# A change to a kernel

A Trainium2 kernel in raw Bass. Each change is traced through the code before it is run; then its result is given, and at the end why.

## The inputs

From the reference program:

~~~python
kernel_name = 'mk_vit_tower_cls_d1_tok_img256_r4_7a7680'
~~~

The reference program's inputs, by name, type and shape:

~~~text
x: float32 [8, 64, 64, 64]
cls_tok: float32 [1, 1, 64]
L0_tok_conv1_w: float32 [16, 64]
L0_tok_conv1_b: float32 [16]
L0_tok_bn_gamma: float32 [16]
L0_tok_bn_beta: float32 [16]
L0_tok_bn_mean: float32 [16]
L0_tok_bn_var: float32 [16]
L0_tok_conv2_w: float32 [9, 16]
L0_tok_conv2_b: float32 [9]
L0_attn_W_Q: float32 [64, 64]
L0_attn_W_K: float32 [64, 64]
L0_attn_W_V: float32 [64, 64]
L0_ffn_attention_mask: float32 [8, 1, 1, 1024]
L0_ffn_wr: float32 [64, 1]
L0_ffn_br: float32 [1]
L0_ffn_w1: float32 [64, 256]
L0_ffn_b1: float32 [256]
L0_ffn_w2: float32 [256, 64]
L0_ffn_b2: float32 [64]
~~~

## The kernel

This version passes the check below. Parts that the changes do not touch are left out, as marked.

~~~python
from contextlib import ExitStack
import concourse.bass as bass
import numpy as np
from concourse import mybir
B, C, H, W = 8, 64, 64, 64
NPAIR = B // 2
CR = C // 4
TAPS = 9
SEQ = C * H + 1
D = W
CH = C * H // 128
HID = 4 * D
# ... lines 13 to 23 left out
NSLOT = CH // 2
NFILL = CH // 4
NQ = CH // 2
NH = HID // 128
LQ, CQ = 4, CH // 4
# ... lines 29 to 33 left out
    at = 0
# ... lines 35 to 106 left out
def vit_tower(nc, x, cls_tok, conv1_w, conv1_b, bn_gamma, bn_beta, bn_mean, bn_var, conv2_w, conv2_b,
# ... lines 108 to 111 left out
    with ExitStack() as ctx:
# ... lines 113 to 152 left out
        xn = sb("xn", [128, CH, 2, D])
# ... lines 154 to 229 left out
        s_prod, s_w = sem("router_products"), sem("router_sums")
        s_cmp, s_cnt, s_chain = sem("count_asked"), sem("count_done"), sem("router_step")
# ... lines 232 to 234 left out
        counting = [s_x, *s_xl, s_out, *s_strip, s_blk, s_conv, s_y3, s_pt, s_patch, s_gen, s_taps, s_app,
                    s_strd, s_sum, s_mean, s_cent, s_sq, s_ss, s_var, s_rstd, s_norm, s_base, s_xt, s_xte, s_qkv,
                    s_rot, s_qk, s_v, s_tr, s_qkt, s_u, s_state, s_sc, s_ret, s_o, s_h2, s_prod, s_w, s_cmp, s_cnt,
                    s_chain, s_hid, s_gelu, s_y, s_yev, s_mul, s_fin, s_cls]
        def at(j, per_pair, n):
            return 1 + max(pair(j) * per_pair + n, 0)
        def is_last(j):
            return pair(j) == NPAIR - 1
        def router_bank(j, n):
            return pa[:, 0, :] if n < NEARLY and not is_last(j) else pt
        def projected(j, t):
            return slot_view(ps[:, 0:2, :] if t == 0 and pair(j) > 0 else pa[:, :, :])
        def counts(j, n):
            k = asked_at_once(n)
            return router_bank(j, n)[:, 14 * (n % 2):14 * (n % 2) + 2 * k].rearrange("p (u k) -> p u k", k=k)
        def thresholds(j, n):
            k = asked_at_once(n)
            return router_bank(j, n)[:, 28:28 + 2 * k].rearrange("p (u k) -> p u k", k=k)
        def choices(j, n):
            at0 = 48 + 16 * (n % 2)
            return router_bank(j, n)[:, at0:at0 + 16].rearrange("p (u k) -> p u k", k=8)
        def asked_at_once(n):
            return 2 ** BITS[n % NDIG] - 1 if n < 2 * NDIG else 1
        def unit(n):
            return float(2 ** sum(BITS[n % NDIG + 1:]))
        def best(j, n):
            return choices(j, n)[:, :, 0:1].rearrange("p u k -> p (u k)")
        def pair(j):
            return j[0] + j[1]
        def rows(g):
            return min(HS, H - HS * g)
        N_SETUP_LOADS = 16 * 15
        N_CONV_LOADS = 16 * 9
# ... lines 268 to 277 stand in the diff
        FIRST_AHEAD = 2
        CLS_STRIPS = (6, 7, 8, 10, 11, 12)
        NCHAIN, NKEYS = 72, 7
        NORMS = 2 * LQ
        NSTORED = 16 * (2 * LQ + 2)
        block = ctx.enter_context(nc.Block())
        def walk(first, retention, involution, ffn):
            first()
            for i in range(NPAIR - 1):
                retention((i, 0))
                involution((i, 1))
                ffn((i, 0), True)
            retention((NPAIR - 1, 0))
            ffn((NPAIR - 1, 0), False)
        @block.sync
        def _(sp):
            loads = [0]
            def load(dst, src):
                loads[0] += 1
                sp.dma_start(dst, src).then_inc(s_load, 16)
            def load_image(j, halves=(0, 1)):
                sp.wait_ge(s_ss, at((j[0], j[1] - 1), NORMS, LQ))
                for n in halves:
                    dst = yraw[:, 0, :, :] if n == 1 and pair(j) == 0 else sq
                    if dst is sq:
                        sp.wait_ge(s_blk, at(j, 2, n))
                    src = x[bass.ds(pair(j) * 2, 2), :, H // 2 * n:H // 2 * (n + 1), :]
                    signal = s_x_first if n == 0 and pair(j) == 0 else s_x
# ... lines 306 to 347 left out
            assert 16 * loads[0] == N_SETUP_LOADS
# ... lines 349 to 353 left out
            def ffn(j, more):
                if more:
                    load_tokens((j[0], j[1] + 1))
                    if not is_last((j[0], j[1] + 1)):
                        load_image((j[0], j[1] + 2), halves=(0,))
                store_result(j)
            def retention(j):
                if not is_last(j):
                    load_image((j[0], j[1] + 1), halves=(1,) if pair(j) else (0, 1))
            walk(first, retention, store_strips, ffn)
            sp.wait_ge(s_out, at((0, NPAIR), NSTORED, 0))
        @block.gpsimd
        def _(pool):
            def centre(j, kind, q):
                m = LQ * kind + q
                pool.wait_ge(s_mean, at(j, NORMS, m + 1))
                pool.wait_ge(s_xt, at(j, 2 * NFILL, NFILL * (kind - 1) + NFILL // LQ * (q + 1)))
                nc.gpsimd.tensor_tensor(quarter(xn, q), quarter(X, q), each_feature(stat(q, 1)),
                                        ALU.subtract).then_inc(s_cent, 1)
            def root(j, kind, q):
                pool.wait_ge(s_var, at(j, NORMS, LQ * kind + q + 1))
                nc.gpsimd.tensor_tensor(st[:, q, 4, :], st[:, q, 3, :], half[:, 0:2 * CQ], ALU.pow).then_inc(s_rstd, 1)
            def normalise(j, kind, q):
                pool.wait_ge(s_rstd, at(j, NORMS, LQ * kind + q + 1))
                nc.gpsimd.tensor_tensor(quarter(xn, q), quarter(xn, q), each_feature(stat(q, 4)),
                                        ALU.mult).then_inc(s_norm, 1)
            def router_product(j, q):
                pool.wait_ge(s_cent, at(j, NORMS, LQ + q + 1))
                pool.wait_ge(s_fin, at(j, LR, 0))
                nc.gpsimd.tensor_tensor(quarter(base, q), quarter(xn, q),
                                        wr_b[:, :].unsqueeze(1).unsqueeze(1).broadcast_to([128, 2, CQ, D]),
# ... lines 385 to 391 stand in the diff
            def add_terms(j, t):
                pool.wait_ge(s_rot, at(j, NSLOT, t + 1))
                pool.wait_ge(s_u, at(j, NSLOT, t - 1))
                a, b = (v[:, t % 2, :].rearrange("p (u e f n) -> p u e f n", u=2, e=2, f=4) for v in (t1, t2))
                o = qk[:, t % 2, :].rearrange("p (f u e n) -> p u e f n", f=4, u=2, e=2)
                nc.gpsimd.tensor_tensor(o[:, :, 0, :, :], a[:, :, 0, :, :], b[:, :, 1, :, :], ALU.subtract)
                nc.gpsimd.tensor_tensor(o[:, :, 1, :, :], a[:, :, 1, :, :], b[:, :, 0, :, :], ALU.add).then_inc(s_qk, 1)
            for s in counting:
                pool.sem_inc(s, 1)
            pool.sem_inc(s_x, 16)
            for border in (xblk[:, :, 0, :], xblk[:, :, H + 1, :],
                           xblk[:, 0, 1:H + 1, 0:1], xblk[:, WB - 1, 1:H + 1, PC - 1:PC]):
                nc.gpsimd.memset(border, 0.0).then_inc(s_pad, 1)
            nc.gpsimd.memset(half[:, :], -0.5).then_inc(s_memz, 1)
            nc.gpsimd.memset(c2rep[:, :], 0.0).then_inc(s_memz, 1)
            pool.wait_ge(s_memz, 2)
            pool.wait_ge(s_setup, 5)
            nc.gpsimd.tensor_tensor(bns[:, 1:2], bns[:, 0:1], half[:, 0:1], ALU.pow).then_inc(s_setup, 1)
            def first():
                for n in (16, 30):
                    pool.wait_ge(s_setup, n)
                    nc.gpsimd.tensor_tensor(cst1[:, 3:4], cst1[:, 2:3], half[0:1, 0:1], ALU.pow).then_inc(s_setup, 1)
                centre((0, 0), 0, 0)
                centre((0, 0), 0, 1)
                for q in range(LQ):
                    root((0, 0), 0, q)
                add_terms((0, 0), 0)
            def retention(j):
                for t in range(NSLOT):
                    if t:
# ... lines 422 to 446 stand in the diff
                keys_made(jn)
                for q in range(LQ):
                    base_quarter(jn, q)
# ... lines 450 to 460 stand in the diff
                    add_terms(nx, 0)
            walk(first, retention, involution, ffn)
        @block.scalar
        def _(act):
            def cut_image(j, n, b):
                if b == 0:
                    act.wait_ge(s_app, at(j, NG, 0))
                    if n == 0 and pair(j) == 0:
                        act.wait_ge(s_x_first, 16)
                    else:
                        act.wait_ge(s_x, at(j, 32, 16 * (n + 1)))
                r0 = 1 + H // 2 * n
                first_col, last_col = max(WS * b - 1, 0), min(WS * b + WS + 1, W)
                d0 = first_col - (WS * b - 1)
                src = yraw[:, 0, :, :] if n == 1 and pair(j) == 0 else sq
                last = nc.scalar.activation(xblk[:, b, r0:r0 + H // 2, d0:d0 + last_col - first_col],
                                            src[:, :, first_col:last_col], ACT.Copy)
                if b == WB - 1:
                    last.then_inc(s_blk, 1)
            def relus(j, ns=range(NCONV)):
                for n in ns:
                    act.wait_ge(s_conv, at(j, NCONV, n + 1))
                    r0 = n * ROWS_PER_CONV
                    src = pa[:, n % 2, :].rearrange("p (g w) -> p g w", w=WS)
                    dst = y3[:, r0:r0 + ROWS_PER_CONV, :].rearrange("p h (b w) -> p (h b) w", w=WS)
                    for rw in range(3):
                        last = nc.scalar.activation(dst[:, :, rw:WS:3], src[:, :, rw:WS:3], ACT.Relu,
                                                    bias=bn3[:, 1, rw:rw + 1], scale=bn3[:, 0, rw:rw + 1])
                    last.then_inc(s_y3, 1)
            def involution(j, norm2=True):
                ahead = CONV_AHEAD if norm2 else FIRST_AHEAD
                relus(j, range(ahead))
                for g in range(NG + 1):
                    if norm2 and g == 1:
                        square((j[0], j[1] - 1), 1, 3)
# ... lines 496 to 518 left out
            def square(j, kind, q):
                m = LQ * kind + q
                act.wait_ge(s_cent, at(j, NORMS, m + 1))
                if kind:
                    act.wait_ge(s_out, at(j, NSTORED, 0))
                else:
                    act.wait_ge(s_blk, at(j, 2, 2))
                    act.wait_ge(s_ss, at(j, NORMS, m - 1))
                nc.scalar.activation(squares(kind, q), quarter(xn, q), ACT.Square).then_inc(s_sq, 1)
            def read_v(j, t):
                act.wait_ge(s_rot, at(j, NSLOT, t + 1))
                act.wait_ge(s_o, at(j, NSLOT, t - VRING + 1))
                nc.scalar.activation(V[:, t % VRING, :, :].rearrange("p c (g n) -> p g c n", g=4),
                                     projected(j, t)[:, :, 2, :, :], ACT.Copy).then_inc(s_v, 1)
            def read_fill(j, kind, n, bank):
                act.wait_ge(s_xt, at(j, 2 * NFILL, NFILL * kind + n + 1))
                if kind:
                    act.wait_ge(s_qkv, at(j, NSLOT, NSLOT))
                else:
                    act.wait_ge(s_hid, at((j[0], j[1] - 1), NQ, 2 * n + 2))
                nc.scalar.activation(xT[:, 4 * n:4 * n + 4, :].rearrange("p c l -> p (c l)"),
                                     bank, ACT.Copy).then_inc(s_xte, 1)
            def retention(j):
                for k in range(NSLOT + 1):
                    for n, first_slot in enumerate((5, 11)):
                        if not is_last(j) and 0 <= k - first_slot < WB:
                            cut_image((j[0], j[1] + 1), n, k - first_slot)
                    if 1 <= k < NSLOT:
                        read_v(j, k)
                    if k >= 1:
                        t = k - 1
                        act.wait_ge(s_tr, at(j, NSLOT, t + 1))
                        act.wait_ge(s_o, at(j, NSLOT, t - QRING + 1))
                        nc.scalar.activation(QKT[:, t % QRING, :, :, :].rearrange("p c a l -> p (c a l)"),
                                             pt[:, :], ACT.Copy).then_inc(s_qkt, 1)
                    if k >= 8 and k % 4 == 0:
                        square(j, 1, k // 4 - 2)
# ... lines 556 to 566 stand in the diff
                            act.wait_ge(s_y, at(j, NQ, k - 1))
                            nc.scalar.activation(hid[:, k % 2, h, :, :],
                                                 ps[:, 2 * (k % 2):2 * (k % 2) + 2, 256 * h:256 * h + 256],
                                                 ACT.Gelu_apprx_tanh, bias=b1t[:, h:h + 1]).then_inc(s_gelu, 1)
                    if more and k >= NQ - NFILL and k < NQ:
                        read_fill((j[0], j[1] + 1), 0, k - NQ + NFILL, pv[:, :])
                    if not more and k in LATE_FILLS:
                        read_fill(j, 1, LATE_FILLS[k], pv[:, :])
                    if k >= 1:
                        q = k - 1
                        act.wait_ge(s_y, at(j, NQ, q + 1))
                        act.wait_ge(s_out, at(j, NSTORED, 0))
                        act.wait_ge(s_ss, at(j, NORMS, NORMS))
                        nc.scalar.activation(yraw[:, :, 2 * q:2 * q + 2, :],
                                             pa[:, q % 2, 0:256].rearrange("p (c u d) -> p u c d", c=2, u=2),
                                             ACT.Copy).then_inc(s_yev, 1)
                if more:
                    read_v((j[0], j[1] + 1), 0)
                act.wait_ge(s_cls, at(j, 1, 1))
                for u in range(2):
                    act.dma_start(out[bass.ds(pair(j) * 2 + u, 1), 0, :], czz[:, D * u:D * u + D]).then_inc(s_out, 16)
            act.dma_start(cst[:, :], consts).then_inc(s_cload, 16)
            act.dma_start(bn5[:, 4:5], bn_var.rearrange("(p a) -> p a", a=1)).then_inc(s_cload, 16)
            act.dma_start(c1w[:, :], conv1_w).then_inc(s_cload, 16)
            act.dma_start(c2t[:, 0:CR], conv2_w).then_inc(s_cload, 16)
            act.dma_start(c2t[:, CR:YROW], conv2_b.rearrange("(p a) -> p a", a=1)).then_inc(s_cload, 16)
            act.wait_ge(s_pad, 4)
            for b in range(WB):
                cut_image((0, 0), 0, b)
            def first():
# ... lines 597 to 600 left out
                for q in range(LQ):
                    square((0, 0), 0, q)
# ... lines 603 to 607 left out
        def _(dve):
            def ln_sum(j, kind, q):
                m = LQ * kind + q
                if kind == 0:
                    dve.wait_ge(s_xl[q], at(j, 32, 32))
                else:
                    dve.wait_ge(s_h2, at(j, NSLOT, NSLOT // LQ * (q + 1)))
                dve.wait_ge(s_norm, at(j, NORMS, m + 1 - LQ))
                nc.vector.tensor_reduce(stat(q, 0), quarter(X, q), AX.X, ALU.add).then_inc(s_sum, 1)
                dve.wait_ge(s_sum, at(j, NORMS, m + 1))
                nc.vector.tensor_scalar(st[:, q, 1, :], st[:, q, 0, :], 1.0 / D, None, ALU.mult).then_inc(s_mean, 1)
# ... lines 619 to 628 left out
            def ln_var(j, kind, q):
                m = LQ * kind + q
                dve.wait_ge(s_sq, at(j, NORMS, m + 1))
                nc.vector.tensor_reduce(stat(q, 2), squares(kind, q), AX.X, ALU.add).then_inc(s_ss, 1)
                dve.wait_ge(s_ss, at(j, NORMS, m + 1))
                nc.vector.tensor_scalar(st[:, q, 3, :], st[:, q, 2, :], 1.0 / D, EPS, ALU.mult, ALU.add).then_inc(s_var, 1)
            def centre(j, kind, q):
                m = LQ * kind + q
                dve.wait_ge(s_mean, at(j, NORMS, m + 1))
                dve.wait_ge(s_cent, at(j, NORMS, m))
                dve.wait_ge(s_xt, at(j, 2 * NFILL, NFILL * (kind - 1) + NFILL // LQ * (q + 1)))
                if kind == 0:
                    dve.wait_ge(s_base, at(j, LQ, 0))
                nc.vector.tensor_tensor(quarter(xn, q), quarter(X, q), each_feature(stat(q, 1)),
                                        ALU.subtract).then_inc(s_cent, 1)
            def normalise(j, kind, q):
                m = LQ * kind + q
                dve.wait_ge(s_rstd, at(j, NORMS, m + 1))
                dve.wait_ge(s_norm, at(j, NORMS, m))
                nc.vector.tensor_tensor(quarter(xn, q), quarter(xn, q), each_feature(stat(q, 4)),
                                        ALU.mult).then_inc(s_norm, 1)
# ... lines 650 to 660 left out
            def first_involution(j):
                for g in range(NG):
# ... lines 663 to 671 left out
                    if g - 1 in CLS_STRIPS:
                        class_token(CLS_STRIPS.index(g - 1))
# ... lines 674 to 782 left out
            def rotate(j, t):
# ... lines 784 to 786 left out
                dve.wait_ge(s_y, at((j[0], j[1] - 1), NQ, NQ - 1 + t % 2))
# ... lines 788 to 793 left out
            def first():
                first_involution((0, 0))
                for q in (0, 1, 2):
                    ln_sum((0, 0), 0, q)
                ln_var((0, 0), 0, 0)
                centre((0, 0), 0, 2)
                ln_var((0, 0), 0, 1)
                ln_sum((0, 0), 0, 3)
                centre((0, 0), 0, 3)
                normalise((0, 0), 0, 0)
                ln_var((0, 0), 0, 2)
                normalise((0, 0), 0, 1)
                ln_var((0, 0), 0, 3)
                normalise((0, 0), 0, 2)
                normalise((0, 0), 0, 3)
# ... lines 809 to 815 left out
                nc.vector.scalar_tensor_tensor(P[:, now:now + 2, :],
                                               P[:, (2 * t - 1) % PRING:(2 * t - 1) % PRING + 1, :].broadcast_to([128, 2, D]),
                                               GAMMA ** 256.0, ps[:, 3, 0:128].rearrange("p (c d) -> p c d", c=2),
                                               ALU.mult, ALU.add).then_inc(s_state, 1)
            def mask_scores(j, t):
                dve.wait_ge(s_sc, at(j, NSLOT, t + 1))
                dve.wait_ge(s_o, at(j, NSLOT, t - 1))
                nc.vector.tensor_tensor(RT[:, t % 2, :, :, :],
                                        ps[:, 0:2, 0:256].rearrange("p u (c n) -> p u c n", c=2),
                                        const("cmask").rearrange("p (c n) -> p c n", c=2).unsqueeze(1)
                                        .broadcast_to([128, 2, 2, 128]),
                                        ALU.mult).then_inc(s_ret, 1)
            def add_residual(j, t):
                dve.wait_ge(s_o, at(j, NSLOT, t + 1))
                xs = X[:, :, 2 * t:2 * t + 2, :]
                nc.vector.tensor_tensor(xs, retained, xs,
                                        ALU.add).then_inc(s_h2, 1)
            def retention(j):
                for k in range(NSLOT + 3):
                    if 1 <= k < NSLOT:
                        rotate(j, k)
                    if 0 <= k - 2 < NSLOT:
                        mask_scores(j, k - 2)
                    if 1 <= k <= NSLOT:
                        states(j, k - 1)
                    if 0 <= k - 3 < NSLOT:
                        add_residual(j, k - 3)
                    if k >= 4 and k % 2 == 0 and (k < NSLOT or is_last(j)):
# ... lines 844 to 855 stand in the diff
                    router_sum(j, 3)
            def result(j, r):
                dve.wait_ge(s_yev, at(j, NQ, NQ // LR * (r + 1)))
                nc.vector.tensor_tensor(piece(yraw, r), piece(yraw, r),
                                        wsel[:, :, 1 + CP * r:1 + CP * r + CP].unsqueeze(3).broadcast_to([128, 2, CP, D]),
                                        ALU.mult).then_inc(s_mul, 1)
                dve.wait_ge(s_mul, at(j, LR, r + 1))
                dve.wait_ge(s_base, at(j, LQ, r * LQ // LR + 1))
# ... lines 864 to 870 stand in the diff
            def link(j, ins):
                chained[0] += 1
                ins.then_inc(s_chain, 1)
                dve.wait_ge(s_chain, at(j, NCHAIN, chained[0]))
            def router_keys(j):
                chained[0] = 0
                dve.wait_ge(s_w, at(j, LQ, LQ))
                dve.wait_ge(s_rstd, at(j, NORMS, NORMS))
                roots = st[:, :, 4, :].rearrange("p q (u c) -> p u q c", u=2)
                link(j, nc.vector.tensor_tensor(wt[:, :, 1:COLS].rearrange("p u (q c) -> p u q c", q=LQ),
                                                wraw[:, :, :].rearrange("p u (q c) -> p u q c", q=LQ), roots, ALU.mult))
                link(j, nc.vector.tensor_scalar(wt[:, :, 1:COLS], wt[:, :, 1:COLS], brt[:, 0:1], None, ALU.add))
                bits = wt[:, :, :].bitcast(i32)
                k0, k1 = key[:, 0, :, :], key[:, 1, :, :]
                link(j, nc.vector.tensor_scalar(k0, bits, 31, -2 ** 31, ALU.arith_shift_right, ALU.bitwise_or))
                link(j, nc.vector.tensor_tensor(k1, k0, bits, ALU.bitwise_xor))
                link(j, nc.vector.tensor_scalar(k0.bitcast(u32), k1.bitcast(u32), 16, None, ALU.logical_shift_right))
                link(j, nc.vector.tensor_scalar(k1, k1, 65535, None, ALU.bitwise_and))
                valid = const("valid").rearrange("p (u c) -> p u c", u=2)
                link(j, nc.vector.scalar_tensor_tensor(hi[:, :, :], k0, 1.0, valid, ALU.add, ALU.mult))
                assert chained[0] == NKEYS
            def bc(j, n):
                return choices(j, n)[:, :, 0:1].broadcast_to([128, 2, COLS])
            def low_halves(j):
                link(j, nc.vector.tensor_tensor(cmp[:, :, :], hi[:, :, :], bc(j, NDIG), ALU.is_equal))
                link(j, nc.vector.tensor_tensor(cmp2[:, :, :], hi[:, :, :], bc(j, NDIG), ALU.is_gt))
                link(j, nc.vector.scalar_tensor_tensor(lo[:, :, :], key[:, 1, :, :], 1.0, cmp[:, :, :], ALU.add, ALU.mult))
                link(j, nc.vector.scalar_tensor_tensor(lo[:, :, :], cmp2[:, :, :], 70000.0, lo[:, :, :], ALU.mult, ALU.add))
# ... lines 899 to 912 left out
            def take_digit(j, n):
                dve.wait_ge(s_cnt, at(j, NREQ, n + 1))
# ... lines 915 to 918 left out
            def router_step(j, n):
                if 1 <= n <= 2 * NDIG:
                    take_digit(j, n - 1)
                if n == NDIG:
                    low_halves(j)
                if n in (0, NDIG):
                    link(j, nc.vector.memset(best(j, n), 1.0))
                if n < 2 * NDIG:
                    next_thresholds(j, n)
                    ask_digit(j, n, hi if n < NDIG else lo)
                elif n == 2 * NDIG:
                    link(j, nc.vector.tensor_tensor(cmp[:, :, :], lo[:, :, :], bc(j, n), ALU.is_gt))
                    with nc.allow_low_precision("counts up to COLS are exact in bfloat16"):
                        nc.vector.tensor_reduce(part[:, 0:2], cmp[:, :, :],
                                                AX.X, ALU.add).then_inc(s_cmp, 1)
                else:
                    dve.wait_ge(s_cnt, at(j, NREQ, n))
                    above = counts(j, n - 1)[:, :, 0:1].rearrange("p u k -> p (u k)")
                    link(j, nc.vector.tensor_scalar(need[:, :], above, -1.0, float(TOPK), ALU.mult, ALU.add))
                    nc.vector.tensor_tensor(tie[:, :, :], lo[:, :, :], bc(j, 2 * NDIG), ALU.is_equal).then_inc(s_cmp, 1)
            def router_select(j):
                dve.wait_ge(s_cnt, at(j, NREQ, NREQ))
                inside, totals = pt[:, 96:96 + 2 * COLS], pt[:, 192:192 + 2 * COLS]
                for u in range(2):
                    link(j, nc.vector.tensor_tensor_scan(rank[:, u, :], const("ones")[:, 0:COLS],
                                                         totals[:, u * COLS:(u + 1) * COLS], 0.0, ALU.mult, ALU.add))
                flat = rank[:, :, :].rearrange("p u c -> p (u c)")
                link(j, nc.vector.tensor_tensor(flat, flat, totals, ALU.subtract))
                link(j, nc.vector.tensor_tensor(flat, flat, inside, ALU.add))
                link(j, nc.vector.tensor_tensor(rank[:, :, :], rank[:, :, :],
                                                need[:, :].unsqueeze(2).broadcast_to([128, 2, COLS]), ALU.is_lt))
                link(j, nc.vector.tensor_tensor(rank[:, :, :], rank[:, :, :], tie[:, :, :], ALU.mult))
                link(j, nc.vector.tensor_tensor(rank[:, :, :], rank[:, :, :], cmp[:, :, :], ALU.add))
                dve.wait_ge(s_out, at(j, NSTORED, 0))
                link(j, nc.vector.tensor_tensor(wsel[:, :, :], rank[:, :, :], wt[:, :, :], ALU.mult))
                cz = czz.rearrange("p (u d) -> p u d", u=2)
                link(j, nc.vector.tensor_tensor(cz, cy.unsqueeze(1).broadcast_to([1, 2, D]),
                                                wsel[0:1, :, 0:1].broadcast_to([1, 2, D]), ALU.mult))
                nc.vector.tensor_tensor(cz, cz, cbase.unsqueeze(1).broadcast_to([1, 2, D]), ALU.add).then_inc(s_cls, 1)
                assert chained[0] == NCHAIN, chained[0]
            def involution_and_router(j):
                jn = (j[0], j[1] - 1)
                ln_var(jn, 1, 2)
                ln_sum(jn, 1, 3)
                for g in range(NG):
                    for u in range(2):
                        mask_taps(j, g, u)
                    if g == 0:
# ... lines 967 to 974 stand in the diff
                        router_step(jn, g - FIRST_ASKING)
                dve.wait_ge(s_patch, at(j, NG, NG))
# ... lines 977 to 1002 stand in the diff
        @block.tensor
        def _(pe):
            mm = nc.tensor.matmul
            def conv(j, n):
                pe.wait_ge(s_y3, at(j, NCONV, n - 1))
                pe.wait_ge(s_rot, at(j, NSLOT, 0))
                pe.wait_ge(s_v, at(j, NSLOT, 0))
                pe.wait_ge(s_blk, at(j, 2, 1 + 2 * n // NCONV))
                r0 = 1 + n * ROWS_PER_CONV
                mm(pa[:, n % 2, :].rearrange("p (h b w) -> p b h w", b=WB, w=WS), w1_conv[:, :],
                   xblk[:, :, r0:r0 + ROWS_PER_CONV, 1:WS + 1], start=True, stop=True).then_inc(s_conv, 1)
            def count(j, n):
                pe.wait_ge(s_cmp, at(j, NREQ, n + 1))
                ties = tie[:, :, :].rearrange("p u c -> p (u c)")
                for hs in (slice(0, 64), slice(64, 128)):
                    if n < NREQ - 1:
                        last = mm(counts(j, n)[hs], ones_b[:, hs], part[:, 0:2 * asked_at_once(n)], start=True, stop=True)
                    else:
                        mm(pt[hs, 96:96 + 2 * COLS], tri_b[:, hs], ties, start=True, stop=True)
                        last = mm(pt[hs, 192:192 + 2 * COLS], ones_b[:, hs], ties, start=True, stop=True)
                last.then_inc(s_cnt, 1)
            def fill(j, kind, n, bank, ahead=0):
                pe.wait_ge(s_norm, at(j, NORMS, LQ * kind + n // (NFILL // LQ) + 1))
                pe.wait_ge(s_xte, at(j, 2 * NFILL, NFILL * kind + n - min(n, ahead)))
                for c in range(4):
                    last = nc.tensor.transpose(bank[:, 128 * c:128 * c + 128],
                                               xn[:, 4 * n + c, :, :].rearrange("p u d -> p (u d)"), const("ident"))
                last.then_inc(s_xt, 1)
# ... lines 1031 to 1060 left out
            def involution(j):
                looped = pair(j) > 0
                jn = (j[0], j[1] - 1)
# ... lines 1064 to 1072 left out
                for k in range(NG + 1):
                    if k < NG:
# ... lines 1075 to 1096 left out
                        if looped and k >= NG - NFILL:
                            fill(jn, 1, k - NG + NFILL, pa[:, 1, :])
                        if looped and k > FIRST_ASKING:
                            count(jn, k - 1 - FIRST_ASKING)
# ... lines 1101 to 1112 left out
                    if not looped and k in CLS_STRIPS:
                        class_token(CLS_STRIPS.index(k))
            def project(j, t, fills=NFILL):
                pe.wait_ge(s_xte, at(j, 2 * NFILL, fills))
                if t == 0 and pair(j) > 0:
                    pe.wait_ge(s_gelu, at((j[0], j[1] - 1), NH * NQ, NH * (NQ - 1)))
                else:
                    pe.wait_ge(s_yev, at((j[0], j[1] - 1), NQ, NQ))
# ... lines 1121 to 1176 left out
            def retention(j):
                pe.wait_ge(s_gelu, at(j, NH * NQ, 0))
# ... lines 1179 to 1184 left out
                for k in range(NSLOT + 3):
# ... lines 1186 to 1198 left out
                    nx = (j[0], j[1] + 1)
                    if k == NSLOT:
                        if not is_last(j):
                            conv(nx, 0)
# ... lines 1203 to 1207 left out
                    if k > NSLOT and is_last(j):
                        for n in (2 * (k - NSLOT) - 2, 2 * (k - NSLOT) - 1):
                            fill(j, 1, n, pa[:, n % 2, :], ahead=1)
                    if k == NSLOT + 1:
                        score(j, k - 2)
                        from_state(j, k - 3)
                        if not is_last(j):
                            conv(nx, 1)
                        output(j, k - 3)
                        if not is_last(j):
                            conv(nx, 2)
                    if k == NSLOT + 2:
                        from_state(j, k - 3)
                        output(j, k - 3)
                        if not is_last(j):
                            conv(nx, 3)
                            conv(nx, 4)
            def ffn(j, more):
                pe.wait_ge(s_split, 10)
                pe.wait_ge(s_h2, at(j, NSLOT, NSLOT))
                pe.wait_ge(s_state, at(j, NSLOT + 1, NSLOT + 1))
                pe.wait_ge(s_qkt, at(j, NSLOT, NSLOT))
                if more:
                    nx = (j[0], j[1] + 1)
                    pe.wait_ge(s_taps, at(nx, 2 * NG, 2 * NG))
                    pe.wait_ge(s_y3, at(nx, NCONV, NCONV))
                    pe.wait_ge(s_patch, at(nx, NG, NG))
                asked = NEARLY - 1 if more else 0
                for k in range(NQ + 1):
                    if k < NQ:
                        pe.wait_ge(s_xte, at(j, 2 * NFILL, NFILL + k // 2 + 1))
                        if more and k == 1:
                            pe.wait_ge(s_strd, at(nx, NG, NG))
                        pe.wait_ge(s_gelu, at(j, NH * NQ, NH * (k - 1)))
                        for h in range(NH):
                            for u in range(2):
                                us = slice(64 * u, 64 * u + 64)
                                last = mm(ps[:, 2 * (k % 2) + u, 256 * h:256 * h + 256],
                                          w1t[us, 128 * h:128 * h + 128],
                                          xT[us, 2 * k:2 * k + 2, :].rearrange("p c l -> p (c l)"),
                                          start=True, stop=True)
                        last.then_inc(s_hid, 1)
                    if more and k >= NQ - NFILL and k < NQ:
# ... lines 1251 to 1257 stand in the diff
                        pe.wait_ge(s_cmp, at(j, NREQ, NEARLY + 1))
                    if k == 1 and not more:
                        pe.wait_ge(s_xte, at(j, 2 * NFILL, NFILL + NFILL // 2))
                    if k >= 1:
                        q = k - 1
                        pe.wait_ge(s_gelu, at(j, NH * NQ, NH * (q + 1)))
                        pe.wait_ge(s_yev, at(j, NQ, q - 1))
                        for l in (0, 64):
# ... lines 1266 to 1272 stand in the diff
                                for h in range(NH):
                                    for l in (0, 64):
                                        last = mm(pa[l:l + 64, q % 2, 128 * c + 64 * u:128 * c + 64 * u + 64],
                                                  hid[:, q % 2, h, u, 128 * c + l:128 * c + l + 64],
                                                  w2t[:, h, :], start=False, stop=(c == 1 and u == 1 and h == NH - 1))
                        last.then_inc(s_y, 1)
                    if more and k == NQ - 1:
                        project(nx, 0, fills=1)
                for n in range(asked, NREQ):
                    count(j, n)
            pe.wait_ge(s_cload, N_CONV_LOADS)
            pe.wait_ge(s_setup, 1)
            mm(pa[0:27, 0, 0:128], const("rep", TAPS), c2rep[:, :], start=True, stop=True).then_inc(s_setup, 1)
            pe.wait_ge(s_setup, 3)
            mm(pa[:, 0, 0:5], const("spread", CR), bn5[:, :], start=True, stop=True)
            for u in range(2):
                mm(pa[64 * u:64 * u + 64, 1, 64 * u:64 * u + 64], c1w[:, :], const("spread", CR)[:, 0:64],
                   start=True, stop=True)
            n = PR * PC
            for rh in range(3):
                last = mm(pv[:, n * rh:n * rh + n], c2bd[:, :], const("sel", 27)[:, n * rh:n * rh + n],
                          start=True, stop=True)
            last.then_inc(s_setup, 1)
            pe.wait_ge(s_setup, 5)
            def first():
                involution((0, 0))
                pe.wait_ge(s_setup, 39)
                pe.wait_ge(s_zero, 2)
                pe.wait_ge(s_tab, 32)
# ... lines 1302 to 1326 left out
~~~

## The check

Each version is built for the chip and then run in the instruction-level simulator with its race detector on. The run must end, and the outputs must be finite and agree with the reference within bounds. A version can fail by a data race, a semaphore race, a deadlock, NaN or inf, wrong values, a read of memory that it has not written, or a refusal by the build. The simulator fills memory that was never written with NaN and refuses most reads of bytes that still belong to an earlier tile. The race detector takes semaphore waits and drains, with what follows from them, as order. Queue order serves between TensorE's matmuls and transposes, except in the row-tile case below; on another engine it does not order a compute instruction's write after an earlier compute instruction's read, whatever the distance. It also counts as data races, when nothing orders them, two engines on one PSUM bank and 32-partition quadrant, reads included; two matmuls from different row tiles of one tiling mode into one bank and quadrant; and two Pool instructions in which different Q7 cores both read or both write the same 16 partitions, the cores being counted from each operand's start partition. A wait on an engine's compute instruction covers its earlier compute instructions. Most reads of SBUF or PSUM bytes last written under another tensor's name are refused, padding included.

## Change 1, to the kernel above

~~~diff
--- before.py
+++ after.py
@@ -268,10 +268,13 @@
         BITS = (3, 3, 3, 3, 2, 2)
         NDIG = len(BITS)
         NREQ = 2 * NDIG + 2
-        SUM_STRIPS = {1: (0,), 3: (1, 2), 4: (3,)}
+        PRODUCTS = (2, 1, 3, 0)
+        SUM_STRIPS = {0: 2, 1: 1, 3: 3, 4: 0}
+        ASK_STEPS = (0, 1, 2, 4, 5, 6, 7)
         FIRST_ASKING = NG - 8
-        TWICE, LATE = 9, 4
+        LATE = 4
         LATE_FILLS = {3: 4, 4: 5, 6: 6, 7: 7}
+        SQUARE_STEPS = (5, 6, 9, 11)
         NEARLY = NG - FIRST_ASKING
         AHEAD = 7
         CONV_AHEAD = 5
@@ -385,7 +388,7 @@
                                         ALU.mult).then_inc(s_prod, 1)
             def base_quarter(j, q):
                 pool.wait_ge(s_norm, at(j, NORMS, LQ + q + 1))
-                pool.wait_ge(s_w, at(j, LQ, q + 1))
+                pool.wait_ge(s_w, at(j, LQ, LQ))
                 nc.gpsimd.tensor_tensor(quarter(base, q), quarter(X, q), quarter(xn, q), ALU.add).then_inc(s_base, 1)
             def keys_made(j):
                 pool.wait_ge(s_chain, at(j, NCHAIN, NKEYS))
@@ -422,25 +425,28 @@
                         add_terms(j, t)
                     if t >= 7 and t % 4 == 3:
                         centre(j, 1, t // 4 - 1)
-                    if t == 8 or t == 13:
-                        router_product(j, t // 5 - 1)
+                    if t == 9 and is_last(j):
+                        router_product(j, 0)
                     if t == 10 or t == 14:
                         root(j, 1, t // 4 - 2)
                     if t == 12:
                         normalise(j, 1, 0)
                 normalise(j, 1, 1)
-                router_product(j, 2)
+                for q in (1, 2) if is_last(j) else PRODUCTS[:2]:
+                    router_product(j, q)
                 if is_last(j):
                     root(j, 1, 2)
                     router_product(j, 3)
                     root(j, 1, 3)
                     keys_made(j)
+                    normalise(j, 1, 3)
                     for q in range(LQ):
                         base_quarter(j, q)
             def involution(j):
                 jn = (j[0], j[1] - 1)
                 root(jn, 1, 2)
-                router_product(jn, 3)
+                for q in PRODUCTS[2:]:
+                    router_product(jn, q)
                 root(jn, 1, 3)
                 normalise(jn, 1, 2)
                 normalise(jn, 1, 3)
@@ -450,11 +456,9 @@
             def ffn(j, more):
                 nx = (j[0], j[1] + 1)
                 if more:
-                    for q in (0, 1, 2):
+                    for q in (0, 1):
                         centre(nx, 0, q)
-                    root(nx, 0, 0)
-                    normalise(nx, 0, 0)
-                    for q in (1, 2, 3):
+                    for q in range(LQ):
                         root(nx, 0, q)
                         normalise(nx, 0, q)
                 if more:
@@ -556,11 +560,12 @@
                 if is_last(j):
                     for n in range(NFILL // 2):
                         read_fill(j, 1, n, pa[:, n % 2, :])
-                    square(j, 1, 3)
             def ffn(j, more):
                 for k in range(NQ + 1):
-                    if more and 4 <= k < 4 + LQ:
-                        square((j[0], j[1] + 1), 0, k - 4)
+                    if more and k in SQUARE_STEPS:
+                        square((j[0], j[1] + 1), 0, SQUARE_STEPS.index(k))
+                    if not more and k == 1:
+                        square(j, 1, 3)
                     if k < NQ:
                         for h in range(NH):
                             act.wait_ge(s_hid, at(j, NQ, k + 1))
@@ -844,12 +849,13 @@
                         ln_half_sum(j, (k - 4) // 4, (k - 4) // 2 % 2)
                     if k >= 9 and k % 4 == 1 and (k < NSLOT or is_last(j)):
                         ln_var(j, 1, k // 4 - 2)
-                    if is_last(j) and k > NSLOT:
-                        router_sum(j, k - NSLOT - 1)
+                    if is_last(j) and k == NSLOT + 1:
+                        router_sum(j, 0)
                     if pair(j) > 0 and 1 <= k <= LR - AHEAD:
                         result((j[0], j[1] - 1), AHEAD + k - 1)
                 if is_last(j):
                     centre(j, 1, 3)
+                    router_sum(j, 1)
                     ln_var(j, 1, 3)
                     router_sum(j, 2)
                     normalise(j, 1, 2)
@@ -864,7 +870,7 @@
                 nc.vector.tensor_tensor(piece(yraw, r), piece(yraw, r), piece(base, r),
                                         ALU.add).then_inc(s_fin, 1)
             def router_sum(j, q):
-                dve.wait_ge(s_prod, at(j, LQ, q + 1))
+                dve.wait_ge(s_prod, at(j, LQ, (q if is_last(j) else PRODUCTS.index(q)) + 1))
                 nc.vector.tensor_reduce(wraw[:, :, CQ * q:CQ * q + CQ], quarter(base, q),
                                         AX.X, ALU.add).then_inc(s_w, 1)
             chained = [0]
@@ -967,8 +973,8 @@
                         centre(jn, 1, 3)
                     if g == 2:
                         ln_var(jn, 1, 3)
-                    for q in SUM_STRIPS.get(g, ()):
-                        router_sum(jn, q)
+                    if g in SUM_STRIPS:
+                        router_sum(jn, SUM_STRIPS[g])
                     if g == FIRST_ASKING:
                         router_keys(jn)
                     if g >= FIRST_ASKING:
@@ -977,26 +983,33 @@
                 router_step(jn, NEARLY)
             def ffn(j, more):
                 nx = (j[0], j[1] + 1)
-                if not more:
-                    router_keys(j)
-                for n in range(NEARLY + 1 if more else 0, NREQ):
-                    router_step(j, n)
-                    if not more and n == 0:
-                        normalise(j, 1, 3)
                 if more:
+                    router_step(j, NEARLY + 1)
+                    router_step(j, NEARLY + 2)
                     ln_sum(nx, 0, 0)
                     ln_sum(nx, 0, 1)
-                router_select(j)
-                if more:
+                    router_step(j, NEARLY + 3)
+                    ln_var(nx, 0, 0)
+                    router_step(j, NEARLY + 4)
+                    ln_sum(nx, 0, 2)
+                    router_step(j, NEARLY + 5)
+                    assert NEARLY + 6 == NREQ
+                    ln_var(nx, 0, 1)
+                    centre(nx, 0, 2)
+                    router_select(j)
                     first_state(nx)
-                    ln_sum(nx, 0, 2)
-                    ln_var(nx, 0, 0)
+                    ln_var(nx, 0, 2)
                     ln_sum(nx, 0, 3)
                     centre(nx, 0, 3)
+                else:
+                    router_keys(j)
+                    for n in range(NREQ):
+                        router_step(j, n)
+                    router_select(j)
                 for r in range(AHEAD if more else LR):
                     result(j, r)
-                    if more and r + 1 < LQ:
-                        ln_var(nx, 0, r + 1)
+                    if more and r == 0:
+                        ln_var(nx, 0, 3)
                 if more:
                     rotate(nx, 0)
             walk(first, retention, involution_and_router, ffn)
@@ -1251,7 +1264,7 @@
                         fill(nx, 0, k - NQ + NFILL, pv[:, :])
                     if not more and k in LATE_FILLS:
                         fill(j, 1, LATE_FILLS[k], pv[:, :])
-                    if k < NQ and (more or k >= LATE) and asked < NREQ:
+                    if k in ASK_STEPS if more else LATE <= k < NQ and asked < NREQ:
                         count(j, asked)
                         asked += 1
                     if k == 1 and more:
@@ -1266,7 +1279,7 @@
                             mm(pa[l:l + 64, q % 2, 0:256].rearrange("p (g d) -> p g d", d=D), ones_b[:, l:l + 64],
                                b2_split[:, :].unsqueeze(1).broadcast_to([128, 4, D]), start=True, stop=False)
                         for c in range(2):
-                            if c and k >= (TWICE if more else LATE) and asked < NREQ:
+                            if c and not more and k >= LATE and asked < NREQ:
                                 count(j, asked)
                                 asked += 1
                             for u in range(2):
~~~

### Trace

1. The diff, hunk by hunk.
   - Constants: adds `PRODUCTS`, `ASK_STEPS` and `SQUARE_STEPS`, gives `SUM_STRIPS` new entries, drops `TWICE`.
   - `base_quarter` waits for all LQ sums on `s_w`.
   - Pool retention and involution: the order of `router_product` (reads `xn`, writes `base`) changes, and the last pair's `normalise(j, 1, 3)` comes to Pool.
   - Pool ffn: only centres 0 and 1 stay first, then root and normalise for q = 0..3.
   - ACT: `square(j, 1, 3)` goes to ffn k = 1, and the next pair's squares go to k = 5, 6, 9, 11.
   - DVE retention, `router_sum`, involution and ffn: sums, `ln_var` and router steps are interleaved anew.
   - PE ffn: counts go at `ASK_STEPS`, and the second count per step is for the last pair only.

2. Sizes: CH = 32, NSLOT = 16, NFILL = 8, NQ = 16, LQ = 4, NORMS = 8, NDIG = 6, NREQ = 14, NEARLY = 8.

3. PE counts. The condition parses as `(k in ASK_STEPS) if more else (LATE <= k < NQ and asked < NREQ)`. With `more`, `asked` starts at 7, and seven steps give counts 7..13. Count 7 at k = 0 uses `pa` bank 0. At k = 1 the wait on `s_cmp` for NEARLY + 1 follows, before y matmuls write that bank. Counts 8..13 use `pt`. This closes.

4. Can DVE and PE deadlock in ffn with `more`? `ln_var(nx, 0, 0)` stands after step 11 and needs the ACT square at k = 5. ACT gets there after y of PE k = 4, which follows count 10. Count 10 needs step 10, which DVE issues before. Step 12 needs count 11 at PE k = 5, whose hid needs gelus through ACT k = 3 only. `ln_var(nx, 0, 1)` needs ACT k = 6, so PE k = 6, whose count 12 needs step 12, already issued. `router_select` needs count 13 at PE k = 7, and step 13 precedes it. Fills of quarters 2 and 3 at PE k = 12 and 14 need squares from ACT k = 9 and 11. No cycle appears in the printed lines; `first_state` and `load_tokens` are left out.

5. Last pair: DVE `ln_var(j, 1, 3)` in retention now waits for ACT's square at ffn k = 1. ACT k = 0 needs only PE's hid 0, which wants `s_xte` NFILL + 1 and finished residuals and states. Those come before `ln_var` on DVE. ACT's first `s_yev` wait for `s_ss` comes after the square in the same trip. No cycle.

6. Pool's `normalise(j, 1, 3)` in the last pair: is it ordered after DVE's `normalise(j, 1, 2)`, which shares `s_norm`? `keys_made` waits for `s_chain` at NKEYS, and the chain's DVE instructions follow that normalise. A wait on an engine's compute instruction covers its earlier compute instructions. The product's earlier read of quarter 3 is covered through `s_prod`, `s_w` and the chain. PE fills 6 and 7 at k = 6 and 7 need this normalise and ACT's reads of the fills before them, which come earlier, so nothing circles.

7. The sums. In the non-last case `router_sum(j, q)` waits for `PRODUCTS.index(q) + 1`: 2→1, 1→2, 3→3, 0→4, matching Pool's issue order. In the last case Pool issues 0, 1, 2, 3 and the wait is q + 1. The counts agree. The changed `base_quarter` wait covers every sum, so the reordered sums cannot satisfy it early.

8. The products' input. `router_product` reads `quarter(xn, q)` and its wait is `pool.wait_ge(s_cent, at(j, NORMS, LQ + q + 1))`, plus `s_fin` of the former pair. `normalise` rewrites `quarter(xn, q)` in place and signals `s_norm`. Does every product still come before its normalise? Before the change product 0 was at t = 8 and product 1 at t = 13. `normalise(j, 1, 0)` is at t = 12 and `normalise(j, 1, 1)` after the loop, so both read the centred values.

9. After the change, pair 0 (not last): t = 12 normalises quarter 0; the loop ends; `normalise(j, 1, 1)` runs; then products 2 and 1; in the involution product 3 and product 0. Products 1 and 0 stand after their normalises. In the last pair product 0 is at t = 9, before t = 12. Then comes `normalise(j, 1, 1)`, and the very next Pool instruction is `router_product(j, 1)`.

10. Is the read of quarter 1 ordered after its rewrite? Product 1 waits for `s_cent` at LQ + 2, raised by the centre at t = 11, before the normalise was issued. In the last pair `s_fin` concerns the previous pair's results. Nothing waits on `s_norm` at LQ + 2 between the two instructions. In the non-last case product 2 lies between, waiting for LQ + 3, raised by the centre at t = 15, also before the normalise. So the write of `xn` quarter 1 and the read right behind it have only the Pool queue between them. The Trainium skill says GpSimd's queue is FIFO, and that completion does not hold back the next Pool instruction. It gives the cross-core case as the stale one; both operands here use the same partitions on the same cores. The check, however, takes waits and drains as order, and neither stands here. Elsewhere in this file dependent Pool reads carry a wait, for example `s_rstd` after a root and `s_norm` in `base_quarter`.

11. What would the values be if the order held? `router_keys` multiplies all of `wraw` by `roots` over all four quarters, `"p q (u c) -> p u q c"`. For quarter 1 in every pair, and quarter 0 in the non-last ones, `xn` already holds the factor from `st[:, q, 4, :]`. Their keys would carry rstd twice, shifting the top-k choice and the weights in `wsel`. No printed line takes the factor back out, so the numbers are finite but wrong as well.

12. Remaining places. Pool's `root` and `normalise` for q = 0..3 in ffn follow `s_var` q + 1, which DVE raises in order 0, 1, 2, 3. DVE's `centre(nx, 0, 2)` waits for `s_cent` 2, so it follows Pool's two centres. The dropped DVE `normalise` took only the waits on `s_rstd` and `s_norm`, dealt with in step 6.

13. Weighing. The counts, sums and moved squares close. The products behind their normalises do not: quarter 1 is read with no wait after the in-place write, adjacent in the last pair and one instruction apart in the others. With the race detector on, that unordered pair is expected to be reported first. If the detector let Pool's queue serve here, wrong router weights would follow. The forecast is a data race on `xn` quarter 1, with wrong values as the second possibility.

Verdict before the run: it fails with a data race (chance of passing: 4 in 100).

### Result

The version failed with a data race.

~~~text
RaceCondition: Single-core race (core 0)
READ(xn) without proper synchronization with prior op WRITE(xn) which is Pool instruction #59, but this READ is only synchronized with Pool instructions through #58.
Prior Instruction I-463 :  PL TensorTensor wait:S[ln_rstd]>=7 out=[dt.float32@xn_set+1024:[[4096, 128], [64, 2], [128, 8], [1, 64]]] in=[dt.float32@xn_set+1024:[[4096, 128], [64, 2], [128, 8], [1, 64]], dt.float32@st_set+144:[[320, 128], [1, 16], [0, 64]]] op=AluOpType.mult  update:S[ln_normed]++1
Current Instruction I-469 :  PL TensorTensor wait:S[result_ready]>=1 out=[dt.float32@base_set+512:[[4096, 128], [2048, 2], [1, 512]]] in=[dt.float32@xn_set+1024:[[4096, 128], [64, 2], [128, 8], [1, 64]], dt.float32@wr_b_set:[[64, 128], [0, 2], [0, 8], [1, 64]]] op=AluOpType.mult  update:S[router_products]++1
~~~

## Trying a fix

Step 10 found this. I-463 is pair 0's `normalise(j, 1, 1)`, Pool instruction #59, waiting `ln_rstd` 7; I-469 is product 1, ordered only through #58. Step 11 extends it: products must read centred values, so the normalises must wait behind their products through `s_prod`.

~~~diff
--- before.py
+++ after.py
@@ -430,10 +430,11 @@
                     if t == 10 or t == 14:
                         root(j, 1, t // 4 - 2)
-                    if t == 12:
+                    if t == 12 and is_last(j):
                         normalise(j, 1, 0)
-                normalise(j, 1, 1)
                 for q in (1, 2) if is_last(j) else PRODUCTS[:2]:
                     router_product(j, q)
                 if is_last(j):
+                    pool.wait_ge(s_prod, at(j, LQ, 3))
+                    normalise(j, 1, 1)
                     root(j, 1, 2)
                     router_product(j, 3)
@@ -449,6 +450,7 @@
                     router_product(jn, q)
                 root(jn, 1, 3)
-                normalise(jn, 1, 2)
-                normalise(jn, 1, 3)
+                pool.wait_ge(s_prod, at(jn, LQ, LQ))
+                for q in range(LQ):
+                    normalise(jn, 1, q)
                 keys_made(jn)
                 for q in range(LQ):
~~~

Every product now reads centred quarters, and each in-place normalise follows its product by an `s_prod` or `s_rstd` wait. `s_norm` still rises in quarter order, and the PE fills that need it come after the DVE strips that Pool waits for. The remaining risk is a left-out wait on an early normalise, or a second fault among the moved `ln_var` and router steps that the first race hid. Chance of passing: 80 in 100.

The patched version passed the check.

The run bears out the cause and the order of products before normalises; no hunk was tested alone, and the patched version was not run on a chip. The patch cures the fault. "must wait behind their products through `s_prod`" is too strong: quarters 2 and 3, and quarter 0 in the last pair, are ordered by `s_rstd`. The last pair's count of 3 also waits for product 2. Given up is the early start of normalises 0 and 1 in non-last pairs, and of normalise 1 in the last. The sentence on the PE fills rested on `NG` and on PE involution lines that are left out.

## Why change 1 failed

The deciding rule is the check's: queue order on Pool does not serve, so a read after a rewrite needs a wait or a drain that covers the rewrite. Before the change, products 0 and 1 stood ahead of roots 0 and 1, and each normalise's `s_rstd` wait covered the earlier read. A chip would be harmed too, by the code (not run): in the non-last pairs product 0 reads quarter 0 after its normalise at t = 12, which product 2's wait covers, so its keys have rstd twice.

The trace in hindsight. The forecast was right. Steps 9 and 10 decided it, with the right pair of instructions.

Step 4 is false where it says "`ln_var(nx, 0, 1)` needs ACT k = 6, so PE k = 6, whose count 12 needs step 12". ACT's square at k = 6 stands before that trip's hid wait, and trip 5 waits for the y of PE k = 5, so PE k = 5 and count 11 suffice. The no-cycle finding stands.

Step 11's doubled rstd is a second fault, not run on its own. The patched version lacks it, since each product now precedes its normalise. The result leaves no doubt that the check does not let Pool's queue order this read. Step 4 leaned on left-out `first_state` and `load_tokens`, and said so.

To carry over. When reads of a buffer are moved on one engine, check on which side of the buffer's in-place rewrite each now stands. A read meant for the old values must come first, with the rewrite ordered after it. Where the rewrite is on the same engine, a read meant for the new values needs a drain between the two, or a wait that counts the signal of the rewrite, of a later compute instruction on that engine, or of work on another engine that had itself waited for one of these. A wait met by an older step orders nothing newer.
